# A change to a kernel

A Trainium2 kernel in raw Bass. Each change is traced through the code before it is run; then its result is given, and at the end why.

## The inputs

From the reference program:

~~~python
kernel_name = 'mk_gnn_preln_d2_gnn_r8_443d4d'
~~~

The reference program's inputs, by name, type and shape:

~~~text
x: float32 [6250, 256]
src: int32 [106250]
dst: int32 [106250]
edge_attr_4: float32 [106250, 4]
edge_attr_8: float32 [106250, 8]
node_vec1: float32 [6250, 1]
L0_gnn_sc_w0: float32 [64, 64]
L0_gnn_sc_w1: float32 [64, 64]
L0_gnn_lin1_w0: float32 [64, 64]
L0_gnn_lin1_w1: float32 [64, 64]
L0_gnn_fc_w1: float32 [8, 64]
L0_gnn_fc_w2: float32 [64, 256]
L0_gnn_lin2_w00: float32 [64, 64]
L0_gnn_lin2_w01: float32 [64, 64]
L0_gnn_lin2_w10: float32 [64, 64]
L0_gnn_lin2_w11: float32 [64, 64]
L1_gnn_W1: float32 [256, 256]
L1_gnn_att_src1: float32 [4, 64]
L1_gnn_att_dst1: float32 [4, 64]
L1_gnn_b1: float32 [256]
L1_gnn_W2: float32 [256, 256]
L1_gnn_att_src2: float32 [4, 64]
L1_gnn_att_dst2: float32 [4, 64]
L1_gnn_b2: float32 [256]
~~~

## The kernel

This version passes the check below. Parts that the changes do not touch are left out, as marked.

~~~python
import math
from contextlib import ExitStack
import concourse.bass as bass
from concourse import mybir
F32 = mybir.dt.float32
I32 = mybir.dt.int32
BF16 = mybir.dt.bfloat16
ALU = mybir.AluOpType
ACT = mybir.ActivationFunctionType
AX = mybir.AxisListType
P = 128
NODES, EDGES, FEAT = 6250, 106250, 256
MUL, HEADS, HID = 64, 4, 64
BLOCKS = -(-NODES // P)
TILES = -(-EDGES // P)
PAIRS = -(-TILES // 2)
STEPS = PAIRS + BLOCKS - 1
SLOTS = 2 * STEPS
CHUNKS = -(-TILES // P)
ROWS = CHUNKS * P
SLOT_CHUNKS = -(-SLOTS // P)
SLOT_COLS = SLOT_CHUNKS * P
GROUP = 16
GROUPS = SLOTS // GROUP
HEAD = HID + 1
SUMS = HEADS * HEAD
ROW = SUMS + HEADS
RING = 8
SCORED = 32
SCORED_GROUPS = SLOTS // SCORED
STEPS_IN = SCORED // 2
HALF = SCORED // 2
SELS = 4
# ... lines 34 to 48 left out
def run_all(n, unroll, body):
    for k in range(n):
        body(k, k % unroll)
def run_ahead(eng, n, ahead, body, unroll=2):
# ... lines 53 to 58 left out
def peeled(k, unroll):
    return isinstance(k, int) and k < unroll
# ... lines 61 to 75 left out
class Chain:
    def __init__(self, eng, sem, per=0):
        self.eng, self.sem, self.per, self.base, self.n = eng, sem, per, 0, 0
    def begin(self, k):
        self.base, self.n = k * self.per, 0
    def __call__(self, ins):
        self.n += 1
        ins.then_inc(self.sem, 1)
        self.eng.wait_ge(self.sem, self.base + self.n)
def build(nc, a, out):
    ctx = ExitStack()
    with ctx:
# ... lines 88 to 90 left out
        def sem(name):
            names[name] = names.get(name, 0) + 1
            held = s.phase.enter_context(nc.semaphore(f"{name}_{names[name]}"))
            s.phase_sems.append(held)
            return held
        def dram(name, shape, dt=F32):
            return nc.dram_tensor(name, shape, dt, kind="Internal").ap()
# ... lines 98 to 101 left out
        def swdge(name, n, counts):
            if name not in s.sent:
                s.sent[name] = [[ctx.enter_context(nc.semaphore(f"{name}{i}")), 0] for i in range(n)]
            before = [(x[0], x[1]) for x in s.sent[name]]
            for x, c in zip(s.sent[name], counts):
                x[1] += c
            return before
        s.swdge = swdge
        s.passed = ctx.enter_context(nc.semaphore("waits_passed"))
        s.sb, s.sem, s.dram = sb, sem, dram
        s.y_rows = dram("y_rows", (BLOCKS * P, FEAT))
        s.res_rows = dram("res_rows", (BLOCKS * P, FEAT))
        s.h_rows = [dram(f"h_rows{n}", (BLOCKS * P, ROW)) for n in (1, 2)]
        s.seg_rows = dram("seg_rows", (SLOT_COLS, 4 * P))
        s.line_rows = dram("line_rows", (SLOT_COLS // SCORED, 6 * SCORED))
# ... lines 117 to 122 stand in the diff
        s.acol = sb("acol", [P, BLOCKS])
        s.src_x = sb("src_x", [P, SLOT_COLS], I32)
        s.dst_x = sb("dst_x", [P, SLOT_COLS])
        s.last_x = sb("last_x", [P, SLOT_COLS])
        s.blk = sb("blk", [1, SLOT_COLS], I32)
        s.idx8 = sb("idx8", [P, GROUPS], I32)
# ... lines 129 to 132 left out
        s.idx = sb("idx", [P, 2, SCORED], I32)
        s.bias = sb("bias", [P, FEAT])
# ... lines 135 to 138 left out
        s.arena = sb("arena", [P, 2 * SCORED * ROW])
        s.big_ring = s.arena[:, :].rearrange("p (r f) -> p r f", f=ROW)
        s.work = s.arena[:, 0:4096]
        s.ring = s.arena[:, 4096:4096 + RING * FEAT].rearrange("p (r f) -> p r f", f=FEAT)
# ... lines 143 to 146 left out
        s.edge_x = s.arena[:, 9472:9472 + 4 * SLOT_COLS].rearrange("p (c s) -> p c s", c=4)
        s.i8 = sb("i8", [P, 4], I32)
        s.w8 = sb("w8", [P, 8 * P])
        s.ps = ctx.enter_context(nc.psum_tensor("ps", [P, 8, 512], F32))
        phase(nc, s, prepare, a)
        phase(nc, s, conv_edges, a)
# ... lines 153 to 161 stand in the diff
        s.phase_sems = []
        program(nc, s, *args)
        with nc.Block() as block:
            @block.gpsimd
            def _(pool):
                for used in s.phase_sems:
                    pool.sem_clear(used)
def prepare(nc, s, a):
    made, put, st_blk, got_blk, line_st, got_next = (s.sem(n) for n in
        ("made", "put", "st_blk", "got_blk", "line_st", "got_next"))
    last_in, iotas, pl, dv = (s.sem(n) for n in ("last_in", "iotas", "pool_step", "dve_step"))
    (g_sd, _), = s.swdge("got_ints", 1, [0])
    (g_e4, _), = s.swdge("got_floats", 1, [0])
    mm_q, q_ok, slot_idx, blk_ok, oddb_ok = (s.sem(n) for n in ("mm_q", "q_ok", "slot_idx", "blk_ok", "oddb_ok"))
    tr, pe_tr, ev, lo_ok, seg_ok, cols_ok, k0_t, k0_sb, next_t = (s.sem(n) for n in
        ("tr", "pe_tr", "ev", "lo_ok", "seg_ok", "cols_ok", "k0_t", "k0_sb", "next_t"))
    last_ok, last_t, rep_ok = (s.sem(n) for n in ("last_ok", "last_t", "rep_ok"))
    wt, wz, hc_ok, t_ok, t_sb, mm_ok, mm_used, y_ok = (s.sem(n) for n in
        ("weights", "weights_zero", "hc_ok", "t_ok", "t_sb", "mm_ok", "mm_used", "y_ok"))
    stored = [s.sem("y_stored") for _ in range(2)]
    res_stored, var_ok, sd_ok, stats_ok, nv, ds_ = (s.sem(n) for n in ("res_stored", "var_ok", "sd_ok", "stats_ok", "norm_step", "scale_step"))
    x_ok = [s.sem("x_ok") for _ in range(7)]
    FIRST = 14
    rooms = {"sums": [s.z, BLOCKS * FEAT, BLOCKS * (FEAT + ROW)], "mid": [s.arena, 6950, 9472],
             "tail": [s.arena, 9472 + 4 * SLOT_COLS, 2 * SCORED * ROW], "low": [s.arena, 1792, 6144]}
    def part(n, room="sums", dt=F32, shape=None):
        held = rooms[room]
        v = held[0][:, held[1]:held[1] + n]
        held[1] += n
        assert held[1] <= held[2]
        if dt is not F32:
            v = v.bitcast(dt)
        return v.rearrange(shape[0], **shape[1]) if shape else v
# ... lines 195 to 207 left out
    keep, d1, until, last = (part(SLOT_COLS, "sums", F32, by_e) for _ in range(4))
    seg_flat = part(4 * SLOT_COLS)
# ... lines 210 to 213 left out
    def small(n, dt=F32):
        v = sm[:, m[0]:m[0] + n]
        m[0] += n
        return v if dt is F32 else v.bitcast(dt)
    io_f, io_p, j_i, jg_i = small(P, I32), small(1, I32), small(SLOT_CHUNKS, I32), small(GROUPS, I32)
    pi, pf = small(8, I32), small(8)
# ... lines 220 to 226 stand in the diff
    hT = wk[:, 512:1024].rearrange("p (u h n) -> p u h n", u=2, h=2)
    ysb = wk[:, 1024:1536].rearrange("p (u f) -> p u f", u=2)
    ain, aself = wk[:, 1536:1536 + BLOCKS], wk[:, 1600:1600 + BLOCKS]
    w = s.wk[:, 0:512].rearrange("p (h f) -> p h f", h=2)
# ... lines 231 to 236 left out
    with nc.Block() as block:
        @block.sync
        def _(sp):
# ... lines 240 to 242 left out
            def rows(n):
# ... lines 244 to 247 left out
            for h in range(2):
                for n, (half, name) in enumerate(((lo, "lin1_w1" if h else "lin1_w0"), (hi, "lin1_w1"),
                                                  (lo, "sc_w1" if h else "sc_w0"), (hi, "sc_w1"))):
                    sp.dma_start(w[half, h, n * MUL:(n + 1) * MUL], a[name]).then_inc(wt, 16)
            for n in range(2, 7):
                rows(n)
# ... lines 254 to 256 left out
                sp.dma_start(s.y_rows[k * P:(k + 1) * P, :], ysb[:, u, :]).then_inc(stored[u], 16)
                sp.wait_ge(mm_used, k + 1)
                sp.dma_start(s.res_rows[k * P:(k + 1) * P, :], row_of(k)).then_inc(res_stored, 16)
            def blocks():
# ... lines 261 to 266 stand in the diff
                sp.wait_ge(lo_ok, 1)
                sp.dma_start(s.lo_rows.rearrange("(c p) e -> p c e", p=P), lo_b.rearrange("p (c e) -> p c e", e=P)).then_inc(put, 16)
                sp.wait_ge(seg_ok, 1)
                for n in range(4):
                    sp.dma_start(s.seg_rows[:, n * P:(n + 1) * P].rearrange("(c p) e -> p c e", p=P), seg[:, n, :, :]).then_inc(put, 16)
            def neighbours():
                sp.wait_ge(k0_sb, 1)
                sp.dma_start(s.keep_line[0:SLOT_COLS, :].rearrange("(c p) o -> c (p o)", p=P), rows2[0:SLOT_CHUNKS, 0:P]).then_inc(line_st, 16)
                sp.dma_start(s.keep_line[SLOT_COLS:SLOT_COLS + P, :].rearrange("n o -> o n"), d1[0:1, 0, :]).then_inc(line_st, 16)
                sp.wait_ge(line_st, 32)
                sp.dma_start(nextk[0:SLOT_CHUNKS, :], s.keep_line[1:SLOT_COLS + 1, :].rearrange("(c p) o -> c (p o)", p=P)).then_inc(got_next, 16)
            def lines():
                sp.wait_ge(rep_ok, 1)
                by_kind = s.line_rows.rearrange("(c g) (t x) -> t c g x", g=P // SCORED, t=6)
                for n in range(6):
                    sp.dma_start(by_kind[n], base6[0:SLOT_CHUNKS, n, :].rearrange("c (g s) -> c g s", s=SCORED)).then_inc(put, 16)
# ... lines 283 to 285 left out
                    if k == at:
                        piece()
            sp.wait_ge(res_stored, 16 * BLOCKS)
            for u in range(2):
# ... lines 290 to 296 stand in the diff
            pool.iota(io_f, [[1, P]], base=0, channel_multiplier=0).then_inc(iotas, 1)
            pool.iota(io_p, [[1, 1]], base=0, channel_multiplier=1).then_inc(iotas, 1)
            pool.iota(j_i, [[64, SLOT_CHUNKS]], base=0, channel_multiplier=0).then_inc(iotas, 1)
            pool.iota(jg_i, [[8, GROUPS]], base=0, channel_multiplier=0).then_inc(iotas, 1)
# ... lines 301 to 304 left out
            for dst, src, got in ((sd, a["sd_rows"], g_sd), (prev, a["prev_rows"], g_sd), (e4, a["ea4_rows"], g_e4)):
                for c in range(SLOT_CHUNKS):
                    pool.indirect_dma_start(out=dst[:, c, :], out_offset=None, in_=src,
                                            in_offset=bass.IndirectOffsetOnAxis(ap=t_slot[:, c:c + 1], axis=0)).then_inc(got, 16)
        @block.vector
        def _(dve):
# ... lines 311 to 315 left out
            def slots():
# ... lines 317 to 328 left out
                half, odd, p16, p8odd, p_and7 = (pf[:, n:n + 1] for n in range(5))
                v.tensor_copy(oddb, odd.broadcast_to([P, P])).then_inc(oddb_ok, 1)
                v.tensor_scalar(thr, s.iota[:, 0:48], 1.0, float(P), ALU.add, ALU.mult)
                v.tensor_scalar(jf, j_i, half, None, ALU.add)
                step(v.tensor_scalar(jg, jg_i, p16, None, ALU.add))
                dve.wait_ge(last_in, 16)
                step(v.tensor_copy(lastd, last_i))
                c3 = cmp[:, 0:48 * CHUNKS].rearrange("p (b c) -> p b c", c=CHUNKS)
# ... lines 337 to 348 stand in the diff
                v.tensor_scalar(t_slot, tf, float(ROWS - 1), None, ALU.min).then_inc(slot_idx, 1)
                v.tensor_copy(bi, bf).then_inc(blk_ok, 1)
                step(v.tensor_scalar(negb, bf, -float(P), None, ALU.mult))
                blocks_of(GROUPS, jg, bg)
                step(v.tensor_tensor(tg, jg, bg, ALU.subtract))
# ... lines 354 to 357 left out
            def segments():
                dve.wait_ge(g_sd, 16 * 2 * SLOT_CHUNKS)
# ... lines 360 to 362 left out
                dve.wait_ge(tr, SLOT_CHUNKS)
# ... lines 364 to 374 left out
                v.tensor_copy(cols2[:, SLOT_CHUNKS:2 * SLOT_CHUNKS], npre[:, :, P - 1]).then_inc(cols_ok, 1)
# ... lines 376 to 382 left out
            def ends():
                dve.wait_ge(k0_t, 1)
                v.tensor_copy(rows2[q8, :], s.ps[q8, 4, 0:2 * P]).then_inc(k0_sb, 1)
            def lines():
# ... lines 387 to 399 left out
                v.memset(by_s(D)[:, :, SCORED - 1:SCORED], -BIG).then_inc(rep_ok, 1)
            def ended():
                dve.wait_ge(next_t, 1)
                v.tensor_scalar(last[:, :, P - 1], s.ps[:, 5, 0:SLOT_CHUNKS], -1.0, 1.0, ALU.mult, ALU.add).then_inc(last_ok, 1)
# ... lines 404 to 438 left out
            for k in range(FIRST):
                done = stats(k)
# ... lines 441 to 443 left out
            more = FIRST
            for k in range(BLOCKS):
# ... lines 446 to 448 left out
                for _ in range(4):
                    if more < BLOCKS:
                        done = stats(more)
# ... lines 452 to 458 left out
        def _(pe):
            t = nc.tensor
            transpose, multiply = pe_tile(pe)
            def slots():
                pe.wait_ge(tr, SLOT_CHUNKS)
                pe.wait_ge(g_e4, 16 * SLOT_CHUNKS)
                for c in range(SLOT_CHUNKS):
# ... lines 466 to 469 left out
                    for q4 in range(4):
                        done = t.transpose(s.ps[:, 4 + c % 2, q4 * P:(q4 + 1) * P], e4[:, c, q4 * P:(q4 + 1) * P], s.ident[:, :])
                    done.then_inc(pe_tr, 1)
                pe.wait_ge(cols_ok, 1)
                pe.wait_ge(ev, SLOT_CHUNKS)
                for n in range(2):
                    done = t.transpose(s.ps[0:SLOT_CHUNKS, 4, n * P:(n + 1) * P], cols2[:, n * SLOT_CHUNKS:(n + 1) * SLOT_CHUNKS], s.ident[:, :])
                done.then_inc(k0_t, 1)
            def neighbours():
                pe.wait_ge(got_next, 16)
                t.transpose(s.ps[:, 5, 0:SLOT_CHUNKS], nextk[0:SLOT_CHUNKS, :], s.ident[0:SLOT_CHUNKS, 0:SLOT_CHUNKS]).then_inc(next_t, 1)
            def ended():
                pe.wait_ge(last_ok, 1)
                for c in range(SLOT_CHUNKS):
                    done = t.transpose(s.ps[:, 6 + c // 4, c % 4 * P:c % 4 * P + P], last[:, c, :], s.ident[:, :])
                done.then_inc(last_t, 1)
# ... lines 486 to 499 left out
        def _(act):
# ... lines 501 to 503 left out
            def slots():
                for c in range(SLOT_CHUNKS):
# ... lines 506 to 508 left out
                    nc.scalar.activation(s.edge_x[:, :, c * P:(c + 1) * P],
                                         s.ps[:, 4 + c % 2, :].rearrange("p (q e) -> p q e", e=P), ACT.Copy).then_inc(ev, 1)
# ... lines 511 to 524 left out
def norm_stats(nc, s, x=None):
    dv, var_ok, sd_ok, x_ok = (s.sem(n) for n in ("dve_step", "var_ok", "sd_ok", "x_ok"))
# ... lines 527 to 584 left out
def pool_wait(pool, s, sem, value):
    pool.wait_ge(sem, value)
    if not isinstance(value, int):
        pool.sem_inc(s.passed)
def conv_edges(nc, s, a):
    wt, wz, idx_ok, pre_ok, h_ok, w_ok, msg_ok, sel_ok, agg_ok, zero_ok, z_ok = (s.sem(n) for n in
        ("weights", "weights_zero", "idx_ok", "pre_ok", "h_ok", "w_ok", "msg_ok", "sel_ok", "agg_ok", "zero_ok", "z_ok"))
    x_ok, v_ok = s.sem("x_ok"), s.sem("v_ok")
    got = s.swdge("ring", RING, [SLOTS // RING * 16] * RING)
# ... lines 594 to 598 left out
    sel = s.arena[:, 7936:8960].rearrange("p (b k n) -> p b k n", b=4, k=2)
    h2 = s.arena[:, 8960:9472].rearrange("p (q a e) -> p q a e", q=2, a=2)
    tail = s.arena[:, 9472 + 4 * SLOT_COLS:2 * SCORED * ROW]
    ring = tail[:, 0:RING * FEAT].rearrange("p (r f) -> p r f", f=FEAT)
# ... lines 603 to 605 left out
    w8 = s.w8[:, :].rearrange("p (q m) -> p q m", q=8)
    ps = s.ps
# ... lines 608 to 611 left out
    with nc.Block() as block:
# ... lines 613 to 628 left out
        def _(pool):
            for g in range(GROUPS):
                u = g % 4
                pool.wait_ge(idx_ok, g + 1)
                for n in range(GROUP):
# ... lines 634 to 637 left out
                    pool.indirect_dma_start(out=ring[:, r, :], out_offset=None, in_=s.y_rows,
                                            in_offset=bass.IndirectOffsetOnAxis(ap=rows_of[:, u, n:n + 1], axis=0)).then_inc(got[r][0], 16)
        @block.scalar
        def _(act):
            def stage(g):
                u = g % 4
                if g >= 4:
                    act.wait_ge(got[RING - 1][0], ((g - 3) * GROUP // RING) * 16 + got[RING - 1][1])
                nc.scalar.activation(rows_of[:, u, :], s.src_x[:, bass.ds(g * GROUP, GROUP)], ACT.Copy).then_inc(idx_ok, 1)
# ... lines 647 to 652 left out
            def scaled(pair):
                if pair >= 3:
                    act.wait_ge(msg_ok, pair - 2)
                for k in range(2):
                    slot = 2 * pair + k
                    arrived, before = got[slot % RING]
# ... lines 659 to 716 left out
        def _(dve):
# ... lines 718 to 728 left out
            def messages(pair):
# ... lines 730 to 743 left out
                v.tensor_tensor(both(m), w[:, :, 0:128].rearrange("p k (c f) -> p k c f", c=2), both(x[:, :, 0:512]), ALU.mult).then_inc(msg_ok, 1)
            def add(pair):
                block = dve.value_load(s.blk[0:1, bass.ds(pair * 2, 1)], min_val=0, max_val=BLOCKS - 1)
                dve.wait_ge(agg_ok, pair + 1)
# ... lines 748 to 763 left out
def conv_out(nc, s, a):
    wt, wz, ld_ok, t_ok, t_sb, mm_ok, x_ok, dv, w_ok = (s.sem(n) for n in
        ("weights", "weights_zero", "res_loaded", "t_ok", "t_sb", "mm_ok", "x_ok", "dve_step", "w_ok"))
    loaded = [s.sem("res_loaded") for _ in range(2)]
# ... lines 768 to 771 left out
    zc, kept = s.sem("z_copied"), s.sem("kept")
# ... lines 773 to 775 left out
    with nc.Block() as block:
        @block.sync
        def _(sp):
# ... lines 779 to 781 left out
            def tile(k, u):
                if not peeled(k, 2):
                    sp.wait_ge(x_ok, k - 1)
                sp.dma_start(res[:, u, :], s.res_rows[bass.ds(k * P, P), :]).then_inc(loaded[u], 16)
                if not peeled(k, 2):
                    keep(k - 2)
            def keep(k):
                sp.dma_start(s.res_rows[bass.ds(k * P, P), :], s.xr[:, bass.ds(k, 1), :].rearrange("p o f -> p (o f)")).then_inc(kept, 16)
# ... lines 790 to 813 left out
        def _(act):
            def tile(k, u):
                if not peeled(k, 2):
                    act.wait_ge(t_ok, k - 1)
                nc.scalar.activation(zb[:, u, :], s.z[:, bass.ds(k * 512, 512)], ACT.Copy).then_inc(zc, 1)
# ... lines 819 to 843 left out
def gat_nodes(nc, s, a):
    names = "wt prep_t prep_sb prep_mm prep_ok in_ok t_ok t_sb mm_ok mm_used dve_step one_ok att_z"
    q = {n: s.sem(n) for n in names.split()}
    stored = [s.sem("h_stored") for _ in range(2)]
# ... lines 848 to 855 left out
    with nc.Block() as block:
        @block.sync
        def _(sp):
            w.load(sp)
            def store(k, u):
                sp.wait_ge(q["mm_used"], k + 1)
                sp.dma_start(s.h_rows[0][bass.ds(k * P, P), :], hrow[:, u, :]).then_inc(stored[u], 16)
# ... lines 863 to 878 left out
        def _(dve):
# ... lines 880 to 883 left out
            def evacuate(k, u):
# ... lines 885 to 891 left out
                v.tensor_copy(s.asd[:, bass.ds(k, 1), :].rearrange("p o h -> p (o h)"), ps[:, FEAT:FEAT + 8]).then_inc(q["mm_used"], 1)
            run_ahead(dve, BLOCKS, lambda k, u: copy_t(dve, k, u), evacuate)
class attention_weights:
# ... lines 895 to 900 left out
    def load(self, sp):
        q, a, nc = self.q, self.a, self.nc
        sp.dma_start(self.all[:, :, 0:FEAT], a["W" + self.name].rearrange("(h p) f -> p h f", p=P)).then_inc(q["wt"], 16)
# ... lines 904 to 922 left out
    def place(self, dve):
        q, s, v = self.q, self.s, self.nc.vector
        v.memset(self.att_flat, 0.0).then_inc(q["att_z"], 1)
        dve.wait_ge(q["prep_t"], 1)
# ... lines 927 to 942 stand in the diff
        v = s.aux[:, o[0]:o[0] + n]
        o[0] += n
        return v if dt is F32 else v.bitcast(dt)
    sel = part(SELS * 2 * P).rearrange("p (b k n) -> p b k n", b=SELS, k=2)
    away = part(2 * 2 * P).rearrange("p (b k n) -> p b k n", b=2, k=2)
    hot = part(HALF * P, BF16).rearrange("p (u e) -> p u e", u=2)
    lo_bc = part(HALF * P, BF16).rearrange("p (u e) -> p u e", u=2)
# ... lines 950 to 957 stand in the diff
    runs = part(2 * P).rearrange("p (t n) -> p t n", t=2)
    run_f, run_b = runs[:, 0, :], runs[:, 1, :]
    ex = part(2 * P).rearrange("p (u n) -> p u n", u=2)
    factor = part(HEADS)
    lin = part(2 * 6 * SCORED).rearrange("p (u t n) -> p u t n", u=2, t=6)
    ends, lines, linesT = (part(2 * SCORED).rearrange("p (t n) -> p t n", t=2) for _ in range(3))
# ... lines 964 to 970 stand in the diff
    bank = [0, 1, 6, 7]
    looked = ps[:, 2, 0:256].rearrange("p (q s) -> p q s", s=SCORED)
    scT, scale_ps, max_ps, row_ps = ps[:, 3, 0:P], ps[:, 4, 0:HEADS], ps[:, 5, 0:P], ps[0:1, 5, P:2 * P]
    ADDS = STEPS_IN + 1
    CHAINED = 13
    last_group = SCORED_GROUPS - 1
# ... lines 977 to 992 stand in the diff
                    if not (isinstance(g, int) and g == 0):
                        sp.wait_ge(hot_ok, (g - 1) * 2 + i + 1)
                    sp.dma_start(lo_bc[:, i, :], lo_lines[bass.ds(g * 2 + i, 1), :].broadcast_to([P, HALF * P])).then_inc(lo_in[i], 16)
                if not peeled(g, 2):
                    sp.wait_ge(max_ok, g - 1)
                for h in range(HEADS):
                    sp.dma_start(seg[h * SCORED:(h + 1) * SCORED, u, :, :].rearrange("p t e -> p (t e)"),
                                 s.seg_rows[bass.ds(g * SCORED, SCORED), :]).then_inc(seg_in[u], 16)
                if not peeled(g, 2):
                    sp.wait_ge(f1_ok, g - 1)
                sp.dma_start(lin[:, u, :, :].rearrange("p t n -> p (t n)"), s.line_rows[bass.ds(g, 1), :].broadcast_to([P, 6 * SCORED])).then_inc(lin_in[u], 16)
# ... lines 1004 to 1022 stand in the diff
                    act.wait_ge(msg_ok, (g - 1) * STEPS_IN)
                nc.scalar.activation(ex[:, u, :], diff, ACT.Exp).then_inc(ex_ok, 1)
            def falls(g, u):
                act.wait_ge(fall_ok, g + 1)
                nc.scalar.activation(fe, fall, ACT.Exp).then_inc(f_ok, 1)
            def distance(g, q):
                pair = g * STEPS_IN + q
                if not (isinstance(g, int) and g == 0 and q < 2):
                    act.wait_ge(sel_ok, pair - 1)
                for k in range(2):
                    last = nc.scalar.activation(away[:, q % 2, k, :], s.iota[:, :], ACT.Abs, scale=-1.0, bias=s.dst_x[:, bass.ds(pair * 2 + k, 1)])
                last.then_inc(abs_ok, 1)
            def select(g, q):
                pair = g * STEPS_IN + q
# ... lines 1037 to 1073 stand in the diff
            t = nc.tensor
            pe.wait_ge(parts_ok, 1)
            def look_up(g, u, q):
                pair = g * STEPS_IN + q
                i = q // (HALF // 2)
                block = pe.value_load(s.blk[0:1, bass.ds(pair * 2, 1)], min_val=0, max_val=BLOCKS - 1)
                pe.wait_ge(hot_ok, g * 2 + i + 1)
                if q == 0 and not (isinstance(g, int) and g == 0):
                    pe.wait_ge(own_ok, g)
# ... lines 1083 to 1088 left out
                last.then_inc(look_ok, 1)
            def source(g):
                pe.wait_ge(asc_ok, g + 1)
                if not (isinstance(g, int) and g == 0):
                    pe.wait_ge(scan_ok, g)
                t.transpose(scT, x3[:, 1, :], s.ident[:, :]).then_inc(tr_ok, 1)
            def maxima(g):
                pe.wait_ge(max_ok, g + 1)
# ... lines 1097 to 1099 left out
                t.transpose(row_ps, linesT[:, 0, 0:1], s.ident[:, :]).then_inc(maxT_ok, 1)
            def scale(g):
                pe.wait_ge(f1_ok, g + 1)
                pe.wait_ge(sel_ok, g * STEPS_IN + 1)
                t.matmul(scale_ps, sel[0:1, 0, 0, :], f1, start=True, stop=True).then_inc(scale_ok, 1)
            def collect(g, u, q):
                pair = g * STEPS_IN + q
                pe.wait_ge(msg_ok, pair + 1)
                pe.wait_ge(sel_ok, pair + 1)
# ... lines 1109 to 1115 stand in the diff
                for q in range(STEPS_IN):
                    if not final and q == 8:
                        source(g + 1)
                    if not final and q == 11:
                        maxima(g + 1)
                    collect(g, u, q)
                    if not final:
                        if 0 <= q - 1 < STEPS_IN // 2:
                            look_up(g + 1, 1 - u, 2 * (q - 1))
                            look_up(g + 1, 1 - u, 2 * (q - 1) + 1)
            for q in range(STEPS_IN):
# ... lines 1127 to 1132 left out
        def _(dve):
# ... lines 1134 to 1136 left out
            def one_hot(g, i):
                dve.wait_ge(lo_in[i], g * 16 + 16)
                if not (isinstance(g, int) and g == 0):
                    dve.wait_ge(look_ok, (g - 1) * STEPS_IN + (i + 1) * (STEPS_IN // 2))
                v.tensor_scalar(hot[:, i, :], lo_bc[:, i, :], s.p_f[:, :], None, ALU.is_equal).then_inc(hot_ok, 1)
            def scans(g, u):
                chain.begin(g)
                dve.wait_ge(seg_in[u], (g - u) * 32 + 64)
                dve.wait_ge(tr_ok, g + 1)
                v.tensor_tensor_scan(run_f[:, ::-1], seg[:, u, 0, :], scT, -BIG, ALU.add, ALU.max).then_inc(scan_ok, 1)
                dve.wait_ge(scan_ok, g + 1)
                chain(v.tensor_tensor_scan(run_b[:, ::-1], seg[:, u, 1, ::-1], run_f, -BIG, ALU.add, ALU.max))
            def carry(g, u):
# ... lines 1150 to 1161 left out
                if not (isinstance(g, int) and g == 0):
                    dve.wait_ge(maxT_ok, g)
                chain(v.transpose(linesT, lines))
            def maxima(g, u):
                chain(v.scalar_tensor_tensor(seg_m, seg[:, u, 2, :], linesT[:, 0, 0:1], run_b, ALU.add, ALU.max))
                v.scalar_tensor_tensor(seg_max, seg[:, u, 3, :], linesT[:, 1, 0:1], seg_m, ALU.add, ALU.max).then_inc(max_ok, 1)
            def edges(g, u):
                dve.wait_ge(maxT_ok, g + 1)
                dve.wait_ge(own_ok, g + 1)
                dve.wait_ge(asc_ok, g + 1)
                chain(v.tensor_tensor(x3[:, 0, :], max_ps, x3[:, 2, :], ALU.max))
                chain(v.tensor_tensor(w3, x3, ad.unsqueeze(1).broadcast_to([P, 3, P]), ALU.add))
                flat = w3.rearrange("p t n -> p (t n)")
                chain(v.scalar_tensor_tensor(flat, flat, 0.2, flat, ALU.mult, ALU.max))
                if not (isinstance(g, int) and g == 0):
                    dve.wait_ge(ex_ok, g)
                v.tensor_tensor(diff, w3[:, 1, :], w3[:, 0, :], ALU.subtract).then_inc(diff_ok, 1)
# ... lines 1179 to 1185 stand in the diff
                assert chain.n == CHAINED
            def fallen(g, u):
                dve.wait_ge(f_ok, g + 1)
                v.scalar_tensor_tensor(f1, fe, -1.0, lin[0:1, u, 5, 0:1].broadcast_to([1, HEADS]), ALU.add, ALU.mult).then_inc(f1_ok, 1)
            def rescale(g):
                block = dve.value_load(s.blk[0:1, bass.ds(g * SCORED, 1)], min_val=0, max_val=BLOCKS - 1)
                dve.wait_ge(scale_ok, g + 1)
                v.tensor_scalar(factor, scale_ps, 1.0, None, ALU.add).then_inc(factor_ok, 1)
                dve.wait_ge(factor_ok, g + 1)
                if not (isinstance(g, int) and g == 0):
                    dve.wait_ge(z_ok, g * ADDS)
                dst = s.sums[:, bass.ds(block * ROW, SUMS)].rearrange("p (h f) -> p h f", h=HEADS)
                v.tensor_tensor(dst, dst, factor.unsqueeze(2).broadcast_to([P, HEADS, HEAD]), ALU.mult).then_inc(z_ok, 1)
# ... lines 1199 to 1209 stand in the diff
                dve.wait_ge(agg_ok, pair + 1)
                dve.wait_ge(z_ok, g * ADDS + 1 + q)
                dst = s.sums[:, bass.ds(block * ROW, ROW)]
                v.tensor_tensor(dst, ps[:, bank[q % 4], 0:ROW], dst, ALU.add).then_inc(z_ok, 1)
            def group(g, u, final=False):
                for q in range(STEPS_IN):
                    if q + 2 < STEPS_IN:
                        message(g, u, q + 2)
                    elif not final:
                        message(g + 1, 1 - u, q + 2 - STEPS_IN)
                    if q == 0:
                        if not (isinstance(g, int) and g == 0):
                            add(g - 1, STEPS_IN - 1)
                        rescale(g)
                    else:
                        add(g, q - 1)
                    if not final:
                        n = {0: 0, 2: 1}.get(q)
                        if n is not None:
# ... lines 1229 to 1234 stand in the diff
            step(v.tensor_copy(parts[:, :, 1, :], rest))
            step(v.tensor_copy(wide, parts[:, :, 1, :]))
            step(v.tensor_tensor(rest, rest, wide, ALU.subtract))
            v.tensor_copy(parts[:, :, 2, :], rest).then_inc(parts_ok, 1)
            for i in range(2):
                one_hot(0, i)
            v.memset(prev, -BIG)
            v.memset(lines[:, 1, SCORED - 1:SCORED], -BIG)
# ... lines 1243 to 1251 left out
def own_shares(nc, s, exp_ok, sums_ok, room):
    own, share, rec = (room[:, n * BLOCKS * HEADS:(n + 1) * BLOCKS * HEADS].rearrange("p (k h) -> p k h", h=HEADS) for n in range(3))
    sums = s.sums.rearrange("p (k f) -> p k f", f=ROW)
    total = sums[:, :, 0:SUMS].rearrange("p k (h f) -> p k h f", h=HEADS)[:, :, :, HID]
    def on_act(act):
        nc.scalar.activation(own, sums[:, :, SUMS:ROW], ACT.Exp, scale=-1.0).then_inc(exp_ok, 1)
    def on_dve(dve):
        v = nc.vector
        step = Chain(dve, sums_ok)
# ... lines 1261 to 1265 left out
def gat_between(nc, s, a):
    names = "wt prep_t prep_sb prep_mm prep_ok att_z own_exp shared bias_ok own_t t_ok x_mul x_ok neg_ok exp_ok in_ok tr_ok tr_sb mm_ok mm_used one_ok hrow_ok"
    q = {n: s.sem(n) for n in names.split()}
    B = 8
    loaded, stored = ([s.sem(n) for _ in range(B)] for n in ("own_rows", "h_stored"))
    rooms = {"arena": [s.arena, 0], "aux": [s.aux, 0]}
    def part(n, room="arena"):
        held = rooms[room]
        held[1] += n
        return held[0][:, held[1] - n:held[1]]
# ... lines 1276 to 1281 left out
    ps = s.ps
    by_head = lambda r: r.rearrange("p (h f) -> p h f", h=HEADS)
    feats = lambda r: by_head(r[:, 0:SUMS])[:, :, 0:HID]
    def wide(t, k):
        return t[:, bass.ds(k, 1), :].rearrange("p o h -> p (o h)").unsqueeze(2).broadcast_to([P, HEADS, HID])
    with nc.Block() as block:
        @block.sync
        def _(sp):
            w.load(sp)
            sp.dma_start(s.bias[:, :], a["b1"].rearrange("(o n) -> o n", o=1).broadcast_to([P, FEAT])).then_inc(q["bias_ok"], 16)
            def load(k, u):
                if not peeled(k, B):
                    sp.wait_ge(q["own_t"], k - B + 1)
                sp.dma_start(hself[:, u, :], s.h_rows[0][bass.ds(k * P, P), :]).then_inc(loaded[u], 16)
            def store(k, u):
                sp.wait_ge(q["mm_used"], k + 1)
                sp.dma_start(s.h_rows[1][bass.ds(k * P, P), :], hrow[:, u, :]).then_inc(stored[u], 16)
# ... lines 1299 to 1302 left out
        def _(pool):
            pool.wait_ge(q["bias_ok"], 16)
            pool.wait_ge(q["shared"], 3)
            def own(k, u):
                pool.wait_ge(loaded[u], (k - u) * (16 // B) + 16)
                if not peeled(k, B):
                    pool.wait_ge(q["x_ok"], k - B + 1)
                pool.tensor_tensor(by_head(t[:, u, :]), feats(hself[:, u, :]), wide(share, k), ALU.mult).then_inc(q["own_t"], 1)
# ... lines 1311 to 1315 left out
        def _(act):
# ... lines 1317 to 1325 left out
            def copy_t(k, u):
                act.wait_ge(q["tr_ok"], k + 1)
                if not peeled(k, B):
                    act.wait_ge(q["mm_ok"], k - B + 1)
                nc.scalar.activation(hT[:, u, :, :].rearrange("p h n -> p (h n)"), ps[:, u % 4, 0:FEAT], ACT.Copy).then_inc(q["tr_sb"], 1)
            def evacuate(k, u):
# ... lines 1332 to 1337 left out
                nc.scalar.activation(s.asd[:, bass.ds(k, 1), :].rearrange("p o h -> p (o h)"), ps[:, 4 + u % 4, FEAT:FEAT + 8], ACT.Copy).then_inc(q["mm_used"], 1)
            run_stages(act, BLOCKS, B, [negative, exp, lambda k, u: None, copy_t, lambda k, u: None, evacuate])
        @block.tensor
        def _(pe):
            w.multiply(pe)
            def transpose(k, u):
# ... lines 1344 to 1348 left out
                last.then_inc(q["tr_ok"], 1)
# ... lines 1350 to 1358 left out
        def _(dve):
# ... lines 1360 to 1364 left out
            def divide(k, u):
# ... lines 1366 to 1368 left out
                v.tensor_tensor(by_head(x[:, u, :]), feats(sums), wide(rec, k), ALU.mult).then_inc(q["x_mul"], 1)
# ... lines 1370 to 1373 left out
            def elu(k, u):
                dve.wait_ge(q["exp_ok"], k + 1)
                if not peeled(k, B):
                    dve.wait_ge(q["tr_ok"], k - B + 1)
                v.scalar_tensor_tensor(hc[:, u, :], e[:, u, :], -1.0, x[:, u, :], ALU.add, ALU.max).then_inc(q["in_ok"], 1)
            run_stages(dve, BLOCKS, B, [divide, join, lambda k, u: None, elu])
def gat_out(nc, s, a, out):
    names = "own_exp shared bias_ok own_t t_ok x_mul x_ok neg_ok exp_ok elu_ok out_ok"
    q = {n: s.sem(n) for n in names.split()}
    B = 8
    loaded, res_in, stored = ([s.sem(n) for _ in range(B)] for n in ("own_rows", "res_loaded", "stored"))
    o = [0]
    def part(n):
        v = s.arena[:, o[0]:o[0] + n]
        o[0] += n
        return v
# ... lines 1390 to 1393 left out
    by_head = lambda r: r.rearrange("p (h f) -> p h f", h=HEADS)
    feats = lambda r: by_head(r[:, 0:SUMS])[:, :, 0:HID]
    def wide(t, k):
        return t[:, bass.ds(k, 1), :].rearrange("p o h -> p (o h)").unsqueeze(2).broadcast_to([P, HEADS, HID])
    with nc.Block() as block:
        @block.sync
        def _(sp):
            sp.dma_start(s.bias[:, :], a["b2"].rearrange("(o n) -> o n", o=1).broadcast_to([P, FEAT])).then_inc(q["bias_ok"], 16)
            def load(k, u):
                if not peeled(k, B):
                    sp.wait_ge(q["own_t"], k - B + 1)
                sp.dma_start(hself[:, u, :], s.h_rows[1][bass.ds(k * P, P), :]).then_inc(loaded[u], 16)
            def residual(k, u):
                if not peeled(k, B):
                    sp.wait_ge(q["out_ok"], k - B + 1)
                sp.dma_start(res[:, u, :], s.res_rows[bass.ds(k * P, P), :]).then_inc(res_in[u], 16)
            run_stages(sp, BLOCKS, B, [load, lambda k, u: None, residual])
        @block.gpsimd
        def _(pool):
            pool.wait_ge(q["bias_ok"], 16)
            pool.wait_ge(q["shared"], 3)
            def own(k, u):
                pool.wait_ge(loaded[u], (k - u) * (16 // B) + 16)
                if not peeled(k, B):
                    pool.wait_ge(q["x_ok"], k - B + 1)
                pool.tensor_tensor(by_head(t[:, u, :]), feats(hself[:, u, :]), wide(share, k), ALU.mult).then_inc(q["own_t"], 1)
# ... lines 1420 to 1468 left out
def kernel(**inputs):
# ... lines 1470 to 1474 left out
    def rows(x, count, fill):
# ... lines 1476 to 1506 left out
~~~

## The check

Each version is built for the chip and then run in the instruction-level simulator with its race detector on. The run must end, and the outputs must be finite and agree with the reference within bounds. A version can fail by a data race, a semaphore race, a deadlock, NaN or inf, wrong values, a read of memory that it has not written, or a refusal by the build. The simulator fills memory that was never written with NaN and refuses most reads of bytes that still belong to an earlier tile. The race detector takes semaphore waits and drains, with what follows from them, as order. Queue order serves between TensorE's matmuls and transposes, except in the row-tile case below; on another engine it does not order a compute instruction's write after an earlier compute instruction's read, whatever the distance. It also counts as data races, when nothing orders them, two engines on one PSUM bank and 32-partition quadrant, reads included; two matmuls from different row tiles of one tiling mode into one bank and quadrant; and two Pool instructions in which different Q7 cores both read or both write the same 16 partitions, the cores being counted from each operand's start partition. A wait on an engine's compute instruction covers its earlier compute instructions. Most reads of SBUF or PSUM bytes last written under another tensor's name are refused, padding included.

## Change 1, to the kernel above

~~~diff
--- before.py
+++ after.py
@@ -117,6 +117,7 @@
         s.lo_rows = dram("lo_rows", (SLOT_COLS, P), BF16)
         s.keep_line = dram("keep_line", (SLOT_COLS + P, 1))
         s.block_line = dram("block_line", (SLOT_COLS, 1), I32)
+        s.done_line = dram("done_line", (SLOT_COLS, 1), I32)
         s.ident = sb("ident", [P, P])
         s.iota = sb("iota", [P, P])
         s.p_f = sb("p_f", [P, 1])
@@ -153,9 +154,9 @@
         phase(nc, s, conv_out, a)
         phase(nc, s, norm_stats)
         phase(nc, s, gat_nodes, a)
-        phase(nc, s, gat_edges, s.h_rows[0])
+        phase(nc, s, gat_edges, a, s.h_rows[0])
         phase(nc, s, gat_between, a)
-        phase(nc, s, gat_edges, s.h_rows[1])
+        phase(nc, s, gat_edges, a, s.h_rows[1])
         phase(nc, s, gat_out, a, out)
 def phase(nc, s, program, *args):
     with ExitStack() as s.phase:
@@ -220,7 +221,8 @@
     last_i, lastd, thr, cnt, qb = small(CHUNKS, I32), small(CHUNKS), small(48), small(48), small(48)
     jf, bf, tf, negb = (small(SLOT_CHUNKS) for _ in range(4))
     jg, bg, tg = (small(GROUPS) for _ in range(3))
-    t_slot, bi = small(SLOT_CHUNKS, I32), small(SLOT_CHUNKS, I32)
+    t_slot, bi, di = (small(SLOT_CHUNKS, I32) for _ in range(3))
+    j1, df = (small(SLOT_CHUNKS) for _ in range(2))
     flat = lambda v: v.rearrange("p c e -> p (c e)")
     wk = s.work
     hc = wk[:, 0:512].rearrange("p (u f) -> p u f", u=2)
@@ -261,6 +263,7 @@
                 sp.wait_ge(blk_ok, 1)
                 with nc.allow_non_contiguous_dma(reason="1024 words, once"):
                     sp.dma_start(s.block_line.rearrange("(c p) o -> p (c o)", p=P), bi).then_inc(st_blk, 16)
+                    sp.dma_start(s.done_line.rearrange("(c p) o -> p (c o)", p=P), di).then_inc(put, 16)
                 sp.wait_ge(st_blk, 16)
                 sp.dma_start(s.blk[:, :], s.block_line.rearrange("n o -> o n")).then_inc(got_blk, 16)
             def segments():
@@ -290,7 +293,7 @@
                 sp.wait_ge(stored[u], 16 * ((BLOCKS + 1 - u) // 2))
             sp.wait_ge(got_blk, 16)
             sp.wait_ge(made, 16)
-            sp.wait_ge(put, 16 * 11)
+            sp.wait_ge(put, 16 * 12)
         @block.gpsimd
         def _(pool):
             step = Chain(pool, pl)
@@ -337,12 +340,15 @@
                 step(v.tensor_tensor(c3, lastd.unsqueeze(1).broadcast_to([P, 48, CHUNKS]), thr.unsqueeze(2).broadcast_to([P, 48, CHUNKS]), ALU.is_lt))
                 v.tensor_reduce(cnt, c3, AX.X, ALU.add).then_inc(q_ok, 1)
                 dve.wait_ge(mm_q, 1)
+                v.tensor_scalar(j1, jf, 1.0, None, ALU.add)
                 step(v.tensor_scalar(qb, s.ps[:, 4, 0:48], float(PAIRS - 1), None, ALU.min))
-                step(v.tensor_tensor(qb, qb, s.iota[:, 0:48], ALU.add))
                 def blocks_of(n, jv, bv):
                     c3 = cmp[:, 0:n * 48].rearrange("p (j b) -> p j b", b=48)
                     step(v.tensor_tensor(c3, qb.unsqueeze(1).broadcast_to([P, n, 48]), jv.unsqueeze(2).broadcast_to([P, n, 48]), ALU.is_lt))
                     step(v.tensor_reduce(bv, c3, AX.X, ALU.add))
+                blocks_of(SLOT_CHUNKS, j1, df)
+                v.tensor_tensor(di, df, j1, ALU.add)
+                step(v.tensor_tensor(qb, qb, s.iota[:, 0:48], ALU.add))
                 blocks_of(SLOT_CHUNKS, jf, bf)
                 step(v.tensor_tensor(tf, jf, bf, ALU.subtract))
                 step(v.tensor_scalar(tf, tf, 2.0, odd, ALU.mult, ALU.add))
@@ -927,16 +933,18 @@
         v.tensor_copy(self.wT.rearrange("p i o -> p (i o)"), s.ps[:, 4, :]).then_inc(q["prep_sb"], 1)
         dve.wait_ge(q["prep_mm"], 1)
         v.tensor_copy(self.all[:, :, FEAT:FEAT + 8], s.ps[:, 5, 0:16].rearrange("p (h f) -> p h f", h=2)).then_inc(q["prep_ok"], 1)
-def gat_edges(nc, s, h_rows):
-    idx_ok, parts_ok, hot_ok, look_ok, own_ok, asc_ok, tr_ok, scan_ok, max_ok, maxT_ok = (s.sem(n) for n in
-        ("idx_ok", "parts_ok", "hot_ok", "look_ok", "own_ok", "asc_ok", "tr_ok", "scan_ok", "max_ok", "maxT_ok"))
+def gat_edges(nc, s, a, h_rows):
+    parts_ok, hot_ok, look_ok, own_ok, asc_ok, tr_ok, scan_ok, max_ok, maxT_ok = (s.sem(n) for n in
+        ("parts_ok", "hot_ok", "look_ok", "own_ok", "asc_ok", "tr_ok", "scan_ok", "max_ok", "maxT_ok"))
     diff_ok, ex_ok, tail_ok, fall_ok, f_ok, f1_ok, scale_ok, factor_ok, zero_ok = (s.sem(n) for n in
         ("diff_ok", "ex_ok", "tail_ok", "fall_ok", "f_ok", "f1_ok", "scale_ok", "factor_ok", "zero_ok"))
     abs_ok, sel_ok, msg_ok, agg_ok, z_ok, dv, up_ok = (s.sem(n) for n in
         ("abs_ok", "sel_ok", "msg_ok", "agg_ok", "z_ok", "dve_step", "up_ok"))
     seg_in, lin_in, lo_in = ([s.sem(n) for _ in range(2)] for n in ("seg_in", "lin_in", "lo_in"))
-    turns = [(SCORED_GROUPS + 1 - u) // 2 for u in range(2)]
-    got = s.swdge("got_h", 2, [t * SCORED * 16 for t in turns])
+    lists_in, landed, need_ok = s.sem("lists_in"), s.sem("landed"), s.sem("need_ok")
+    KEPT, QUAD = 32, 4
+    got = s.swdge("ring", RING, [PAIRS // QUAD // RING * 2 * QUAD * 16] * RING)
+    assert PAIRS % (QUAD * RING) == 0 and RING * QUAD == KEPT
     ring = s.big_ring
     o = [0]
     def part(n, dt=F32):
@@ -950,8 +958,13 @@
     seg = part(2 * 4 * P).rearrange("p (u t e) -> p u t e", u=2, t=4)
     parts = part(BLOCKS * 8 * PARTS // 2, BF16).rearrange("p (k q n) -> p k q n", q=PARTS, n=8)
     parts_flat = parts.rearrange("p k q n -> p (k q n)")
-    rest = part(BLOCKS * 8).rearrange("p (k n) -> p k n", n=8)
-    wide = part(BLOCKS * 8).rearrange("p (k n) -> p k n", n=8)
+    msgs = part(SELS * 2 * ROW).rearrange("p (b k f) -> p b k f", b=SELS, k=2)
+    tails = part(2 * P).rearrange("p (u n) -> p u n", u=2)
+    src_d = s.src_x[:, 0:2 * PAIRS]
+    done = s.w8[0:1, 0:2 * PAIRS].bitcast(I32)
+    HALVES = 2 * SCORED_GROUPS
+    need, ends_at, at_block = s.w8[0:1, 832:832 + HALVES].bitcast(I32), s.w8[0:1, 896:896 + HALVES], s.w8[0:1, 960:960 + HALVES]
+    rest, wide = (msgs.rearrange("p b k f -> p (b k f)")[:, n * BLOCKS * 8:(n + 1) * BLOCKS * 8].rearrange("p (k n) -> p k n", n=8) for n in range(2))
     x3 = part(3 * P).rearrange("p (t n) -> p t n", t=3)
     w3 = part(3 * P).rearrange("p (t n) -> p t n", t=3)
     ad, seg_m, seg_max, diff, rise = (part(P) for _ in range(5))
@@ -964,7 +977,11 @@
     chain_f, chain_b = (part(SCORED) for _ in range(2))
     prev, fresh = part(1), part(1)
     fall, f1, fe = (part(HEADS)[0:1, :] for _ in range(3))
-    assert o[0] <= BLOCKS * FEAT
+    assert o[0] <= BLOCKS * FEAT, o[0]
+    def kept_rows(eng, item):
+        block = eng.value_load(s.blk[0:1, 2 * item:2 * item + 1], min_val=max(0, item - PAIRS + 1), max_val=min(item, BLOCKS - 1))
+        pair = item - block
+        return bass.ds((pair & (KEPT - 1)) * 2, 2)
     heads = lambda t: t.rearrange("p (h s) -> p h s", h=HEADS)
     at0 = lambda t: heads(t)[:, :, 0]
     ps = s.ps
@@ -977,16 +994,24 @@
     with nc.Block() as block:
         @block.gpsimd
         def _(pool):
-            def gather(g, u):
-                pool_wait(pool, s, idx_ok, g + 1)
-                for n in range(SCORED):
-                    if n % 2 == 0 and not peeled(g, 2):
-                        pool_wait(pool, s, agg_ok, (g - 2) * STEPS_IN + n // 2 + 1)
-                    pool.indirect_dma_start(out=ring[:, u * SCORED + n, :], out_offset=None, in_=h_rows,
-                                            in_offset=bass.IndirectOffsetOnAxis(ap=s.idx[:, u, n:n + 1], axis=0)).then_inc(got[u][0], 16)
-            run_all(SCORED_GROUPS, 2, gather)
+            pool.wait_ge(lists_in, 32)
+            def arrived(n):
+                sem, before = got[n % RING]
+                pool.wait_ge(sem, (n // RING + 1) * 2 * QUAD * 16 + before)
+                pool.sem_inc(landed, QUAD)
+            for pair in range(PAIRS):
+                if pair >= KEPT:
+                    pool_wait(pool, s, msg_ok, pool.value_load(done[0:1, 2 * (pair - KEPT):2 * (pair - KEPT) + 1], min_val=1, max_val=STEPS))
+                for n in (2 * pair, 2 * pair + 1):
+                    pool.indirect_dma_start(out=ring[:, n % (2 * KEPT), :], out_offset=None, in_=h_rows,
+                                            in_offset=bass.IndirectOffsetOnAxis(ap=src_d[:, n:n + 1], axis=0)).then_inc(got[pair // QUAD % RING][0], 16)
+                if pair % QUAD == 1 and pair >= QUAD:
+                    arrived(pair // QUAD - 1)
+            arrived(PAIRS // QUAD - 1)
         @block.sync
         def _(sp):
+            sp.dma_start(src_d, a["src_t"][:, 0:2 * PAIRS]).then_inc(lists_in, 16)
+            sp.dma_start(done, s.done_line.rearrange("n o -> o n")[:, 0:2 * PAIRS]).then_inc(lists_in, 16)
             lo_lines = s.lo_rows.rearrange("(t k) e -> t (k e)", k=HALF)
             def load(g, u):
                 for i in range(2):
@@ -1004,19 +1029,20 @@
             run_all(SCORED_GROUPS, 2, load)
         @block.scalar
         def _(act):
-            def stage(g, u):
-                nc.scalar.activation(s.idx[:, u, :], s.src_x[:, bass.ds(g * SCORED, SCORED)], ACT.Copy).then_inc(idx_ok, 1)
             def own(g, u):
                 act.wait_ge(look_ok, (g + 1) * STEPS_IN)
                 nc.scalar.activation(x3[:, 2, :], ps[:, 2, 0:P], ACT.Copy)
                 nc.scalar.activation(ad, ps[:, 2, P:2 * P], ACT.Copy).then_inc(own_ok, 1)
-            def source(g, u, more):
-                act.wait_ge(got[u][0], ((g - u) * 8 + 16) * SCORED + got[u][1])
-                if not (isinstance(g, int) and g == 0):
+            def source(g, half):
+                if half == 0 and g:
                     act.wait_ge(fall_ok, g)
-                nc.scalar.activation(heads(x3[:, 1, :]), ring[:, u * SCORED:(u + 1) * SCORED, SUMS:ROW].rearrange("p s h -> p h s"), ACT.Copy).then_inc(asc_ok, 1)
-                if more:
-                    stage(g + 2, u)
+                places = [(q, kept_rows(act, g * STEPS_IN + q)) for q in range(8 * half, 8 * half + 8)]
+                pairs_in = act.value_load(need[0:1, 2 * g + half:2 * g + half + 1], min_val=1, max_val=PAIRS)
+                act.wait_ge(landed, pairs_in)
+                for q, place in places:
+                    last = nc.scalar.activation(heads(x3[:, 1, :])[:, :, 2 * q:2 * q + 2], ring[:, place, SUMS:ROW].rearrange("p k h -> p h k"), ACT.Copy)
+                if half:
+                    last.then_inc(asc_ok, 1)
             def exps(g, u):
                 act.wait_ge(diff_ok, g + 1)
                 if not peeled(g, 2):
@@ -1037,37 +1063,38 @@
                 act.wait_ge(abs_ok, pair + 1)
                 if not (isinstance(g, int) and g == 0 and q < SELS):
                     act.wait_ge(agg_ok, pair - SELS + 1)
+                if q == 0:
+                    act.wait_ge(tail_ok, g + 1)
+                nc.scalar.activation(msgs[:, pair % SELS, :, SUMS:ROW], heads(tails[:, g % 2, :])[:, :, 2 * q:2 * q + 2].rearrange("p h k -> p k h"), ACT.Copy)
                 nc.scalar.activation(sel[:, q % SELS, :, :].rearrange("p k n -> p (k n)"),
                                      away[:, q % 2, :, :].rearrange("p k n -> p (k n)"), ACT.Relu, scale=-1.0, bias=1.0).then_inc(sel_ok, 1)
             def ahead(g, q, n):
                 return (g, q + n) if q + n < STEPS_IN else (g + 1, q + n - STEPS_IN)
-            def group(g, u, final=False, more=True):
+            def group(g, u, final=False):
                 for q in range(STEPS_IN):
                     if not (final and q + 4 >= STEPS_IN):
                         distance(*ahead(g, q, 4))
                     if not (final and q + 3 >= STEPS_IN):
                         select(*ahead(g, q, 3))
                     if not final:
-                        if q == 7:
-                            source(g + 1, 1 - u, more)
+                        if q in (6, 7):
+                            source(g + 1, q - 6)
                         if q == 10:
                             own(g + 1, 1 - u)
                         if q == 13:
                             exps(g + 1, 1 - u)
                             falls(g + 1, 1 - u)
-            stage(0, 0)
-            stage(1, 1)
+            own(0, 0)
+            act.wait_ge(need_ok, 1)
+            source(0, 0)
+            source(0, 1)
+            exps(0, 0)
+            falls(0, 0)
             for q in range(4):
                 distance(0, q)
                 if q:
                     select(0, q - 1)
-            own(0, 0)
-            source(0, 0, True)
-            exps(0, 0)
-            falls(0, 0)
-            run_all(last_group - 2, 2, group)
-            group(last_group - 2, (last_group - 2) % 2, more=True)
-            group(last_group - 1, (last_group - 1) % 2, more=False)
+            run_all(last_group, 2, group)
             group(last_group, last_group % 2, final=True)
         @block.tensor
         def _(pe):
@@ -1109,7 +1136,7 @@
                 if not (isinstance(g, int) and g == 0 and q < 4):
                     pe.wait_ge(z_ok, g * ADDS + 1 + q - 3 if q >= 4 else (g - 1) * ADDS + 1 + q - 3 + STEPS_IN)
                 for k in range(2):
-                    last = t.matmul(ps[:, bank[q % 4], 0:ROW], sel[:, q % SELS, k, :], ring[:, u * SCORED + 2 * q + k, :], start=(k == 0), stop=(k == 1))
+                    last = t.matmul(ps[:, bank[q % 4], 0:ROW], sel[:, q % SELS, k, :], msgs[:, pair % SELS, k, :], start=(k == 0), stop=(k == 1))
                 last.then_inc(agg_ok, 1)
             def group(g, u, final=False):
                 scale(g)
@@ -1179,7 +1206,9 @@
                 v.tensor_tensor(rise, w3[:, 0, :], w3[:, 2, :], ALU.subtract)
                 chain(v.tensor_tensor(fall, at0(row_ps), at0(x3[0:1, 2, :]), ALU.max))
                 ends = s.last_x[:, bass.ds(g * SCORED, SCORED)].unsqueeze(1).broadcast_to([P, HEADS, SCORED])
-                v.tensor_tensor(ring[:, u * SCORED:(u + 1) * SCORED, SUMS:ROW].rearrange("p s h -> p h s"), heads(rise), ends, ALU.mult).then_inc(tail_ok, 1)
+                if g >= 2:
+                    dve.wait_ge(sel_ok, (g - 1) * STEPS_IN)
+                v.tensor_tensor(heads(tails[:, u, :]), heads(rise), ends, ALU.mult).then_inc(tail_ok, 1)
                 chain(v.tensor_tensor(fall, fall, at0(ad[0:1, :]), ALU.add))
                 chain(v.scalar_tensor_tensor(fall, fall, 0.2, fall, ALU.mult, ALU.max))
                 v.tensor_tensor(fall, fall, at0(w3[0:1, 0, :]), ALU.subtract).then_inc(fall_ok, 1)
@@ -1199,11 +1228,13 @@
             def message(g, u, q):
                 if q == 0:
                     dve.wait_ge(ex_ok, g + 1)
-                    dve.wait_ge(tail_ok, g + 1)
-                r = u * SCORED + 2 * q
-                rows = ring[:, r:r + 2, 0:SUMS].rearrange("p k (h f) -> p k h f", h=HEADS)
+                item = g * STEPS_IN + q
+                place = kept_rows(dve, item)
+                by_head = lambda t: t.rearrange("p k (h f) -> p k h f", h=HEADS)
+                if item >= SELS:
+                    dve.wait_ge(agg_ok, item - SELS + 1)
                 e = heads(ex[:, u, :])[:, :, 2 * q:2 * q + 2].rearrange("p h k -> p k h").unsqueeze(3).broadcast_to([P, 2, HEADS, HEAD])
-                v.tensor_tensor(rows, rows, e, ALU.mult).then_inc(msg_ok, 1)
+                v.tensor_tensor(by_head(msgs[:, item % SELS, :, 0:SUMS]), by_head(ring[:, place, 0:SUMS]), e, ALU.mult).then_inc(msg_ok, 1)
             def add(g, q):
                 pair = g * STEPS_IN + q
                 block = dve.value_load(s.blk[0:1, bass.ds(pair * 2, 1)], min_val=0, max_val=BLOCKS - 1)
@@ -1229,6 +1260,9 @@
                             one_hot(g + 1, n)
                         for piece in {9: (scans, carry, maxima), 12: (edges,), 14: (fallen,)}.get(q, ()):
                             piece(g + 1, 1 - u)
+            v.tensor_copy(at_block, s.blk[0:1, 14:2 * STEPS:16])
+            step(v.tensor_scalar(ends_at, s.iota[0:1, 0:HALVES], 8.0, 8.0, ALU.mult, ALU.add))
+            v.tensor_tensor(need, ends_at, at_block, ALU.subtract).then_inc(need_ok, 1)
             step(v.tensor_copy(parts[:, :, 0, :], s.asd[:, :, :]))
             step(v.tensor_copy(wide, parts[:, :, 0, :]))
             step(v.tensor_tensor(rest, s.asd[:, :, :], wide, ALU.subtract))
~~~

### Trace

1. The diff, hunk by hunk.
 - DRAM tensor `done_line` is added, and `gat_edges` also takes `a`.
 - `prepare` gains small tiles `di`, `j1`, `df`, a `put` DMA, a wait of 16*12, and a new `blocks_of(SLOT_CHUNKS, j1, df)` before `qb` gets its iota.
 - `gat_edges` drops `idx_ok`, adds `lists_in`, `landed`, `need_ok`, and uses the eight "ring" DMA semaphores.
 - New SBUF parts are `msgs` and `tails`. `rest`/`wide` alias `msgs`; `done`, `need`, `ends_at`, `at_block` lie in `s.w8`; `src_d` lies in `src_x`.
 - Pool gathers each of 416 pairs once into a ring of 32 pairs.
 - ACT `source` is split in halves, `select` also copies tails, and the prologue order changes.
 - PE reads `msgs` instead of `ring`. DVE writes `tails` and `msgs`, and computes `need`.

2. Constants. TILES = 831, PAIRS = 416, BLOCKS = 49, STEPS = 464, SLOTS = 928, SCORED_GROUPS = 29, HALVES = 58, SLOT_CHUNKS = 8, ROW = 264. The assertion `PAIRS % (QUAD * RING) == 0` gives 416 % 32 = 0, and RING*QUAD = 32 = KEPT. Both hold.

3. Does `put` reach 12? `lo_rows` gives 1, `seg_rows` 4, `line_rows` 6, `done_line` 1. The sum is 12. The store of `di` follows `blk_ok`, which is on the later `bi` copy, and a wait on an engine's compute instruction covers its earlier compute instructions. Ordered.

4. Ordering in `slots`. `j1` is written unstepped, but the next `step` on `qb` waits beyond it. The compare writes `cmp` after `mm_q`, which depends on `q_ok` and so on the reduce that read `cmp`. The add of iota to `qb` comes after the stepped reduce. `di` reads `df` after its step. No pair is left open.

5. Is `done` the right number? Pair p's last item is p + #{b : q_b <= p}, because item i has block #{q_b + b < i}. The count of items through it is p+1 + #{q_b < p+1}, which is `j1 + df`. `jf` is the slot's item number, 64c + p//2, so slot 2p holds pair p's number, and Pool reads `2 * (pair - KEPT)`. For pair 415 it is 416+48 = 464 = STEPS, within the bound.

6. `need`. Half n ends at item 8n+7, slot 16n+14, as in `s.blk[0:1, 14:2 * STEPS:16]`, 58 elements. `need` = 8n+8 - block = last pair + 1. At n = 57 it is 464-48 = 416. `at_block` and `ends_at` are complete at the step wait, and ACT waits `need_ok` first. In `w8` the ranges are 0:832, 832:890, 896:954 and 960:1018, inside 1024 columns and disjoint.

7. Gather counts. Each semaphore serves 104/8 = 13 quads of 8 gathers, 128 each: 1664, as declared. `arrived(n)` waits (n//8+1)*128 + before. Quad n+8 uses the same semaphore, first issued long after `arrived(n)`, which runs at pair 4n+5. So no other increments can meet the wait, and it takes the full count, as the Trainium skill's DMA page demands. The loop's last trip at pair 413 calls `arrived(102)`, then `arrived(103)` follows. `landed` ends at 416.

8. Ring reuse. Pair p overwrites pair p-32 after `msg_ok` reaches its done number. Those DVE messages read the ring and complete. ACT's score reads for the same group precede `asc_ok`, which DVE waited on in `edges` before the group's messages. Thus one wait covers both readers. PE no longer reads `ring`. The tails no longer overwrite columns 260..263, which a later item with the same pair must see raw.

9. Could the ring lookahead deadlock? `source(g+1, 1)` on ACT at q = 7 needs, at worst, pair P at item 16g+31. Its quad is announced after issue of pair at most P+5, which needs pair P-27 done. That pair's last item is at most 16g+4. DVE issues message 16g+4 at q = 2 of group g; it waits `agg_ok` 16g+1, whose `sel_ok` is from a select well before ACT's q = 7. It advances. For group 0 the sixteen pairs need issue through pair 17, below 32, with no wait. For g+1 = 1 and P = 31, quad 7 is announced after pair 33, needing pair 1, and the same bound holds.

10. The new `tail_ok` wait. `select(g+1, 0)` runs at ACT q = 13. DVE runs `edges(g+1)` at q = 12, needing `own_ok` (ACT q = 10), `asc_ok` (q = 7) and `maxT_ok` (PE before collect 11). Its message 16g+14 needs `agg_ok` 16g+11 and its add needs 16g+12; those selects come at ACT q at most 8. Exps follow in ACT's q = 13, and DVE needs them at q = 14. No cycle. In the prologue, `own`, `source`, `exps` and `falls` use nothing from distances or selects, and PE `scale(0)` awaits select 0 only afterwards.

11. `msgs` has 4 pair slots. DVE waits `agg_ok` item-3 before writing columns 0:260, and ACT waits the same before 260:264. PE waits both `msg_ok` and `sel_ok`, and ACT's copy precedes the `sel_ok` activation. `rest`/`wide` cover the first 784 words. DVE's later chain waits cover their last read before message 0, and ACT's first copy waits `tail_ok`. `tails[u]` is rewritten for group g after `sel_ok` (g-1)*16, which is all of group g-2. Closed.

12. Space in `aux`, in words: 1024+512+2048+2048+1024+588 (three PARTS)+2112+256+384+384+640+256+256+4+384+192+64+2+12 = 12190, against 12544. The margin is 354 words. The small tiles of `prepare` grow by 24 words to 615; the width of `sm` is left out.

13. Operands. The ring copies have shape [P, 4, 2] on both sides. The message is [P, 2, 4, 65]. All are SBUF on DVE/ACT at fp32; the matmul reads SBUF. `kept_rows` bounds: at item 463 the block is at least 48, so pair 415. ACT holds eight such places at once; register limits are not printed. `a["src_t"]` is not defined in printed lines and `kernel` is unchanged, so its presence is not decided here. The tile order 2*pair+k matches the ring if it is the transposed source list.

14. Forecast. No printed line leaves a race, cycle or wrong count. The riskiest access is the gather into a reused ring row, closed by the `msg_ok` wait with the value from `done`. What remains is builder-side: the `sm` width, the `src_t` input, and the masked register expression. The version is expected to pass.

Verdict before the run: it passes the check (chance of passing: 77 in 100).

### Result

The version passed the check. It also gave the right result on a Trainium2 chip.

## Why change 1 passed

A near version failed with a data race:

~~~text
RaceCondition: Single-core race (core 0)
WRITE(arena) without proper synchronization with prior op READ(arena) which is DVE instruction #4167, but this WRITE is only synchronized with DVE instructions through #4166. The current op is SDMA packets on SWDGE queue 0 (qPoolDynamic) engines 0,1,2,3,4,5,6,7,8,9,10,11,12,13,14,15 (#1018 on engine 0).
Prior Instruction I-82109 : DVE TensorTensor out=[dt.float32@z_set+7772:[[25480, 128], [264, 2], [1, 260]]] in=[dt.float32@arena_set:R[DVE_tmp_82122][[16896, 128], [264, 2], [1, 260]], dt.float32@z_set+11278:[[25480, 128], [1, 2], [32, 4], [0, 65]]] op=AluOpType.mult  update:S[msg_ok_2]++1
[cut]
~~~

From that version to this one (the hunks that bear on the fault; 6 others are left out):

~~~diff
--- before.py
+++ after.py
@@ -962,5 +962,7 @@
     tails = part(2 * P).rearrange("p (u n) -> p u n", u=2)
     src_d = s.src_x[:, 0:2 * PAIRS]
-    done = s.w8[0:1, 0:PAIRS].bitcast(I32)
+    done = s.w8[0:1, 0:2 * PAIRS].bitcast(I32)
+    HALVES = 2 * SCORED_GROUPS
+    need, ends_at, at_block = s.w8[0:1, 832:832 + HALVES].bitcast(I32), s.w8[0:1, 896:896 + HALVES], s.w8[0:1, 960:960 + HALVES]
     rest, wide = (msgs.rearrange("p b k f -> p (b k f)")[:, n * BLOCKS * 8:(n + 1) * BLOCKS * 8].rearrange("p (k n) -> p k n", n=8) for n in range(2))
     x3 = part(3 * P).rearrange("p (t n) -> p t n", t=3)
@@ -997,8 +999,8 @@
                 sem, before = got[n % RING]
                 pool.wait_ge(sem, (n // RING + 1) * 2 * QUAD * 16 + before)
-                pool.sem_inc(landed)
+                pool.sem_inc(landed, QUAD)
             for pair in range(PAIRS):
                 if pair >= KEPT:
-                    pool_wait(pool, s, msg_ok, pool.value_load(done[0:1, pair - KEPT:pair - KEPT + 1], min_val=1, max_val=STEPS))
+                    pool_wait(pool, s, msg_ok, pool.value_load(done[0:1, 2 * (pair - KEPT):2 * (pair - KEPT) + 1], min_val=1, max_val=STEPS))
                 for n in (2 * pair, 2 * pair + 1):
                     pool.indirect_dma_start(out=ring[:, n % (2 * KEPT), :], out_offset=None, in_=h_rows,
@@ -1010,5 +1012,5 @@
         def _(sp):
             sp.dma_start(src_d, a["src_t"][:, 0:2 * PAIRS]).then_inc(lists_in, 16)
-            sp.dma_start(done, s.done_line.rearrange("n o -> o n")[:, 0:PAIRS]).then_inc(lists_in, 16)
+            sp.dma_start(done, s.done_line.rearrange("n o -> o n")[:, 0:2 * PAIRS]).then_inc(lists_in, 16)
             lo_lines = s.lo_rows.rearrange("(t k) e -> t (k e)", k=HALF)
             def load(g, u):
~~~

The easiest place to break is Pool's reuse of a ring row. `done_line` is stored per slot, two slots to an item, and slot 2p holds the count for pair p. This version reads `2 * (pair - KEPT)` from a `done` of `2 * PAIRS` words, so the `msg_ok` wait covers the last item that uses the old pair.

The near version read `done[0:1, pair - KEPT:pair - KEPT + 1]`. For pair 33 that is slot 1, which belongs to item 0: the wait is 1 where 2 or more is needed. The message fits exactly. The parts before `msgs` add up to 7244 words, and 7244 + 528 = 7772 is item 1's output. `ex` starts at 11276, and 11278 is q = 1. The unprotected read is therefore message 1, DVE #4167, ordered only through #4166, likely message 0. The SDMA write is likely pair 33 landing on pair 1's rows.

The rule, from the check and the message, is that a DMA overwrite of bytes that compute instructions read needs waits or drains, with what follows from them, covering the last reader. The `landed`/`need` lines bear on when ACT may read rows that have arrived, not on when Pool may overwrite them, so they do not remove this race. The chip run was right. The near version on a chip: not run.

The trace in hindsight. The forecast was right. Step 5 decided it: "slot 2p holds pair p's number, and Pool reads `2 * (pair - KEPT)`" is the very index the near version lacked; step 8 tied that wait to the ring reads. The sum of 12190 words recounts, and the message's 7772 and 11278 confirm its partial sums and PARTS = 3; 615 small words also recounts. The result settles the doubts of steps 12 to 14: the width of `sm`, the presence and order of `src_t`, eight held places and the masked register expression. Step 5's `p//2` rested on left-out lines that make `half`.

To carry over. When a ring's reuse wait takes its value from a table in memory, check the table's stride against the index that reads it, at the first reused rows: here two slots per item against one index per pair.
